# A change to a kernel

A Trainium2 kernel in raw Bass. Each change is traced through the code before it is run; then its result is given, and at the end why.

## The inputs

The reference program's inputs, by name, type and shape:

~~~text
dense_ctx: float32 [1024, 16]
ids: int32 [1024, 39]
tbl_0: float32 [12500, 16]
tbl_1: float32 [12500, 16]
tbl_2: float32 [125000, 16]
tbl_3: float32 [12500, 16]
tbl_4: float32 [1000, 16]
tbl_5: float32 [1250, 16]
tbl_6: float32 [1250, 16]
tbl_7: float32 [12500, 16]
tbl_8: float32 [1250, 16]
tbl_9: float32 [12500, 16]
tbl_10: float32 [125000, 16]
tbl_11: float32 [125000, 16]
tbl_12: float32 [12500, 16]
tbl_13: float32 [1000, 16]
tbl_14: float32 [125000, 16]
tbl_15: float32 [125000, 16]
tbl_16: float32 [125000, 16]
tbl_17: float32 [1000, 16]
tbl_18: float32 [125000, 16]
tbl_19: float32 [1250, 16]
tbl_20: float32 [1250, 16]
tbl_21: float32 [12500, 16]
tbl_22: float32 [1000, 16]
tbl_23: float32 [1000, 16]
tbl_24: float32 [1000, 16]
tbl_25: float32 [1000, 16]
tbl_26: float32 [12500, 16]
tbl_27: float32 [125000, 16]
tbl_28: float32 [1250, 16]
tbl_29: float32 [125000, 16]
tbl_30: float32 [1000, 16]
tbl_31: float32 [1250, 16]
tbl_32: float32 [1000, 16]
tbl_33: float32 [12500, 16]
tbl_34: float32 [12500, 16]
tbl_35: float32 [12500, 16]
tbl_36: float32 [1250, 16]
tbl_37: float32 [1250, 16]
tbl_38: float32 [125000, 16]
W_top1: float32 [400, 512]
b_top1: float32 [512]
W_top2: float32 [512, 256]
b_top2: float32 [256]
W_top3: float32 [256, 1]
L0_rec_f0: float32 [1521, 128]
L0_rec_f1: float32 [4992, 128]
L0_rec_f2: float32 [4992, 128]
~~~

## The kernel

This version passes the check below. Parts that the changes do not touch are left out, as marked.

~~~python
import concourse.bass as bass
from concourse import mybir
from contextlib import ExitStack
FP32 = mybir.dt.float32
F32R = mybir.dt.float32r
I32 = mybir.dt.int32
ALU = mybir.AluOpType
ACT = mybir.ActivationFunctionType
AX = mybir.AxisListType
B, F, D, H = 1024, 39, 16, 128
N1, N2, ND = 512, 256, 16
P = 128
BLK_B = P // D
TILE_B = 4 * BLK_B
QUADS = B // P
# ... lines 16 to 29 stand in the diff
D_OPS = sum(min(4, F - 4 * q) for q in D_PIECES)
PARTS = 4 * len(A_PIECES)
# ... lines 32 to 38 stand in the diff
S_SUM = [x + 7 for x in S_PAIR]
S_G = [2, 12, 22, 32]
S_G_FIRST = [2, 12, 22, 38]
L3_STEP = 3
S_L3 = range(25, 25 + F // L3_STEP)
S_L3_COPY = 38
S_H1 = range(41, 41 + N1 // P)
S_RELU1 = range(45, 47)
S_H2 = range(50, 50 + N2 // P)
S_RELU2 = 52
# ... lines 49 to 61 stand in the diff
            return ctx.enter_context(nc.sbuf_tensor(name, shape, dt))
        def bank(name):
            return ctx.enter_context(nc.psum_tensor(name, [P, 512], FP32))
# ... lines 65 to 87 stand in the diff
        pairs_hi = [sb(f"pairs_hi{i}", [KPART, COLS], F32R) for i in range(2)]
        pairs_lo = [sb(f"pairs_lo{i}", [KPART, COLS], F32R) for i in range(2)]
        cur1_hi = [sb(f"cur1_hi{i}", [P, COLS], F32R) for i in range(2)]
        cur1_lo = [sb(f"cur1_lo{i}", [P, COLS], F32R) for i in range(2)]
# ... lines 92 to 98 stand in the diff
        h2 = sb("h2", [P, N2 // P, P])
        sum2, sum3 = h2[:, 0, :], h2[:, 1, :]
        y = sum1[0:1, :]
        pieces = [bank(f"pieces{i}") for i in range(BANKS)]
        xbank = bank("xbank")
        cur1_bank = bank("cur1_bank")
        gbank = bank("gbank")
        h_sums = [xbank[:, m * P:(m + 1) * P] for m in range(N1 // P)]
        h1_last = [pieces[m][:, 0:P] for m in range(N1 // P)]
        h2_last = [pieces[4][:, m * P:(m + 1) * P] for m in range(N2 // P)]
        w0_raw = partners[1][:, 0:2, :].rearrange("p j c -> p (j c)")[:, 0:PAIRK * H].rearrange(
            "p (k m) -> p k m", m=H)
        w0_swapped = partners[1][:, 2:4, :].rearrange("p j c -> p (j c)")[:, 0:PAIRK * H].rearrange(
            "p (k m) -> p k m", m=H)
        w1_raw = [(parts[i][:, 0:n, :], slice(i * PARTS * H, (i * PARTS + n) * H))
                  for i, n in ((0, PARTS), (1, F - PARTS))]
        shift_rows = G[0:F].rearrange("p t f b -> p (t f b)")[:, 0:PAIRK * KPART].rearrange(
            "p (k r) -> p k r", r=KPART)
        x_wide = t["x_wide"]
        const_loaded = sem("const_loaded")
        w0_loaded = sem("w0_loaded")
# ... lines 120 to 137 stand in the diff
        pairs_ready = sem("pairs_ready")
        pairs_hi_ready = sem("pairs_hi_ready")
        pairs_lo_ready = sem("pairs_lo_ready")
        pairs_used = sem("pairs_used")
        cur1_hi_ready = sem("cur1_hi_ready")
        cur1_lo_ready = sem("cur1_lo_ready")
        sum1_ready = sem("sum1_ready")
        l2d_ready = sem("l2d_ready")
        l2a_ready = sem("l2a_ready")
        acc_done = sem("acc_done")
        prod_done = sem("prod_done")
# ... lines 149 to 155 stand in the diff
        l3_copied = sem("l3_copied")
        h1_ready = sem("h1_ready")
        h1_copied = sem("h1_copied")
        h2_ready = sem("h2_ready")
        h2_copied = sem("h2_copied")
        y_ready = sem("y_ready")
        y_copied = sem("y_copied")
        out_stored = sem("out_stored")
        block = ctx.enter_context(nc.Block())
        def wait(eng, s, value):
            if not isinstance(value, int) or value > 0:
                eng.wait_ge(s, value)
        def value(eng, v):
            if not isinstance(v, int):
                eng.compute_val(v)
            return v
        def over_quads(eng, quad):
            quad(0, True, False)
            with eng.Fori(1, QUADS - 1) as u:
                quad(u, False, False)
# ... lines 176 to 186 stand in the diff
                         t["w0"][0:whole, :].rearrange("(k p) m -> p k m", p=KPART)).then_inc(w0_loaded, 16)
            sp.dma_start(w0_raw[0:LAST_ROWS, PAIRK - 1, :], t["w0"][whole:, :]).then_inc(w0_loaded, 16)
            sp.dma_start(w0_swapped[F:KPART, 0, :], t["w0_swapped"][0:KPART - F, :]).then_inc(w0_loaded, 16)
            sp.dma_start(w0_swapped[:, 1:PAIRK - 1, :], t["w0_swapped"][KPART - F:whole - F, :].rearrange(
# ... lines 191 to 252 stand in the diff
                pool.wait_ge(acc_done, (g + 1) * D_OPS)
                pool.tensor_tensor(v[:, 0:8], v[:, 0:8], v[:, 8:16], ALU.add).then_inc(tree_done, 1)
                pool.wait_ge(tree_done, g * TREE + 1)
                pool.tensor_tensor(v[:, 0:4], v[:, 0:4], v[:, 4:8], ALU.add).then_inc(tree_done, 1)
# ... lines 257 to 324 stand in the diff
                    f = 4 * q + r
# ... lines 326 to 336 stand in the diff
                wait(act, pairs_used, g - 1)
                nc.scalar.activation(pairs_hi[buf][0:rows, :], pairs[buf][0:rows, :], ACT.Copy
                                     ).then_inc(pairs_hi_ready, 1)
            def copy_cur1_hi(tile, i):
                act.wait_ge(pairs_used, (tile + 1) * PAIRK)
                wait(act, l2d_ready, (tile - 1) * 4 * len(D_PIECES))
                nc.scalar.activation(cur1_hi[i % 2][:], cur1_bank[:], ACT.Copy).then_inc(cur1_hi_ready, 1)
            def copy_g(u, n):
                g = u * BLOCKS + n
                act.wait_ge(g_ready, g + 1)
# ... lines 347 to 353 stand in the diff
                wait(act, y_ready, u)
                nc.scalar.activation(sum2.rearrange("p (t b) -> p t b", b=TILE_B), G[:, :, F, :], ACT.Copy)
                nc.scalar.activation(sum3, xbank[:, 0:P], ACT.Copy).then_inc(l3_copied, 1)
            def relu1(u, half, sums=h_sums):
                act.wait_ge(h1_ready, u + 1)
                wait(act, h2_ready, u)
                for m in range(half * N1 // P // 2, (half + 1) * N1 // P // 2):
                    last = nc.scalar.activation(h1[:, m, :], sums[m], ACT.Relu,
                                                bias=bt1[:, m:m + 1])
                last.then_inc(h1_copied, 1)
            def relu2(u, sums=h_sums):
                act.wait_ge(h2_ready, u + 1)
                act.wait_ge(h1_ready, u + 1)
                for m in range(N2 // P):
                    last = nc.scalar.activation(h2[:, m, :], sums[m], ACT.Relu,
                                                bias=bt2[:, m:m + 1])
                last.then_inc(h2_copied, 1)
            def copy_y(u):
                act.wait_ge(y_ready, u + 1)
                nc.scalar.activation(sum1[0:1, bass.ds(u * P, P)], xbank[0:1, 0:P], ACT.Copy).then_inc(y_copied, 1)
            act.wait_ge(w1_loaded, 2 * 16)
            for part, cols in w1_raw:
                last = nc.scalar.activation(w1_hi[:, cols], part.rearrange("p f m -> p (f m)"), ACT.Copy)
            last.then_inc(w1_hi_ready, 1)
            act.wait_ge(w0_summed, 1)
# ... lines 379 to 394 stand in the diff
                    for s in range(4 * PIECES):
                        n, q = 4 * i + s // PIECES, s % PIECES
                        if q in A_PIECES:
# ... lines 398 to 405 stand in the diff
                            elif not first:
                                copy_g(u - 1, BLOCKS + n - G_LAG)
                        at = 4 * PIECES * i + s
                        if not first:
                            if at == S_L3_COPY:
                                copy_l3(u - 1)
                            if at in S_RELU1:
                                relu1(u - 1, S_RELU1.index(at))
                            if at == S_RELU2:
# ... lines 415 to 422 stand in the diff
            u = QUADS - 1
            for n in range(BLOCKS - G_LAG, BLOCKS):
                copy_g(u, n)
            copy_l3(u)
            relu1(u, 0, h1_last)
# ... lines 428 to 431 left out
        def _(dve):
            def sum_piece(u, n, q):
                g, i = u * BLOCKS + n, D_PIECES.index(q)
                if i == 0:
                    dve.wait_ge(prod_done, g * len(A_PIECES) + 1)
                dve.wait_ge(l2d_ready, g * len(D_PIECES) + i + 1)
                src = pieces[(n * PIECES + q) % BANKS]
                for r in range(min(4, F - 4 * q)):
                    f, e = 4 * q + r, 4 * i + r
                    acc = parts[n % 2][:, r, :]
                    if i > 0 and r % 2 == 0:
                        dve.wait_ge(acc_done, g * D_OPS + min(e - 2, D_OPS))
                    nc.vector.scalar_tensor_tensor(acc, src[:, r * H:(r + 1) * H], x_cols[n // 4][:, n % 4, f:f + 1],
                                                   acc, ALU.mult, ALU.add).then_inc(acc_done, 1)
# ... lines 446 to 459 stand in the diff
                                        ALU.mult).then_inc(pairs_ready, 1)
            def take_pairs_low(tile, i, k):
                g, buf, rows = tile * PAIRK + k, (i * PAIRK + k) % 2, rows_of(k)
                dve.wait_ge(pairs_hi_ready, g + 1)
                wait(dve, pairs_used, g - 1)
                nc.vector.tensor_tensor(pairs_lo[buf][0:rows, :], pairs[buf][0:rows, :],
                                        pairs_hi[buf][0:rows, :].bitcast(FP32), ALU.subtract
                                        ).then_inc(pairs_lo_ready, 1)
            def take_cur1(tile, col, i):
# ... lines 469 to 471 left out
                nc.vector.tensor_reduce(sum1[:, bass.ds(col, TILE_B)],
                                        cur1_bank[:].rearrange("p (b d) -> p b d", d=D), AX.X, ALU.add
                                        ).then_inc(sum1_ready, 1)
            def add_last_parts():
                g, v, out4 = QUADS * BLOCKS - 1, parts[(BLOCKS - 1) % 2], tails[(BLOCKS - 1) % 2]
                dve.wait_ge(prod_done, (g + 1) * len(A_PIECES))
                dve.wait_ge(acc_done, (g + 1) * D_OPS)
                nc.vector.tensor_tensor(v[:, 0:8], v[:, 0:8], v[:, 8:16], ALU.add).then_inc(tree_done, 1)
                dve.wait_ge(tree_done, g * TREE + 1)
                nc.vector.tensor_tensor(v[:, 0:4], v[:, 0:4], v[:, 4:8], ALU.add).then_inc(tree_done, 1)
                dve.wait_ge(cur2_ready, g - 1)
                dve.wait_ge(tree_done, g * TREE + 2)
                nc.vector.tensor_tensor(out4[:], v[:, 0:4], v[:, 16:20], ALU.add).then_inc(tree_done, 1)
            def halve_tails(u, n):
                g, v = u * BLOCKS + n, tails[n % 2]
                dve.wait_ge(tree_done, (g + 1) * TREE)
                nc.vector.tensor_tensor(v[:, 0:2], v[:, 0:2], v[:, 2:4], ALU.add).then_inc(halved, 1)
            def finish_cur2(u, n):
                g, v = u * BLOCKS + n, tails[n % 2]
                wait(dve, g_ready, g - 1)
                dve.wait_ge(halved, g + 1)
                nc.vector.tensor_tensor(cur2[n % 2][:], v[:, 0], v[:, 1], ALU.add).then_inc(cur2_ready, 1)
# ... lines 494 to 496 left out
            for rows, ks in ((KPART, slice(0, PAIRK - 1)), (LAST_ROWS, slice(PAIRK - 1, PAIRK))):
                last = nc.vector.tensor_tensor(w0_raw[0:rows, ks, :], w0_raw[0:rows, ks, :], w0_swapped[0:rows, ks, :],
                                               ALU.add)
            last.then_inc(w0_summed, 1)
            dve.wait_ge(w0_hi_ready, 1)
            for rows, ks in ((KPART, slice(0, PAIRK - 1)), (LAST_ROWS, slice(PAIRK - 1, PAIRK))):
                last = nc.vector.tensor_tensor(w0_lo[0:rows, ks, :], w0_raw[0:rows, ks, :],
                                               w0_hi[0:rows, ks, :].bitcast(FP32), ALU.subtract)
            last.then_inc(w0_lo_ready, 1)
            dve.wait_ge(w1_hi_ready, 1)
            for part, cols in w1_raw:
                last = nc.vector.tensor_tensor(w1_lo[:, cols], part.rearrange("p f m -> p (f m)"),
                                               w1_hi[:, cols].bitcast(FP32), ALU.subtract)
            last.then_inc(w1_lo_ready, 1)
            make_first_pairs(0)
            for k in range(1, PAIRK):
                make_first_pairs(k)
                take_pairs_low(0, 0, k - 1)
            take_pairs_low(0, 0, PAIRK - 1)
            take_cur1(0, 0, 0)
            def quad(u, first, last):
                for i in range(TILES):
                    tile, more = u * TILES + i, not (last and i == TILES - 1)
                    for s in range(4 * PIECES):
# ... lines 521 to 523 left out
                        if q in (Q_HALVE, Q_FINISH):
# ... lines 525 to 527 left out
                            elif not first:
                                step(u - 1, BLOCKS + n - 2)
                        if more and s in S_PAIR:
                            make_pairs(tile + 1, i + 1, S_PAIR.index(s))
                        if more and s in S_LOW:
                            take_pairs_low(tile + 1, i + 1, S_LOW.index(s))
                        if more and s == S_SUM[-1] + 2:
                            take_cur1(tile + 1, (tile + 1) * TILE_B, i + 1)
            over_quads(dve, quad)
            halve_tails(QUADS - 1, BLOCKS - 2)
            finish_cur2(QUADS - 1, BLOCKS - 2)
            add_last_parts()
            halve_tails(QUADS - 1, BLOCKS - 1)
# ... lines 541 to 557 stand in the diff
            def sum_pairs(tile, i, k):
                g, buf, rows = tile * PAIRK + k, (i * PAIRK + k) % 2, rows_of(k)
                pe.wait_ge(pairs_lo_ready, g + 1)
                if k == 0:
                    wait(pe, cur1_lo_ready, tile)
                    wait(pe, sum1_ready, tile)
                hi, lo = pairs_hi[buf][0:rows, :], pairs_lo[buf][0:rows, :]
                nc.tensor.matmul(cur1_bank[:], w0_hi[0:rows, k, :], hi, start=k == 0, stop=False)
                nc.tensor.matmul(cur1_bank[:], w0_lo[0:rows, k, :], hi, start=False, stop=False)
                nc.tensor.matmul(cur1_bank[:], w0_hi[0:rows, k, :], lo, start=False, stop=k == PAIRK - 1
                                 ).then_inc(pairs_used, 1)
            def layer2_piece(u, n, q):
                width = min(4, F - 4 * q) * H
                dst = pieces[(n * PIECES + q) % BANKS]
                g, back = (u * BLOCKS + n, q - BANKS) if q >= BANKS else (u * BLOCKS + n - 1, q - BANKS + PIECES)
                if back in D_PIECES:
                    wait(pe, acc_done, g * D_OPS + min(4 * (D_PIECES.index(back) + 1), D_OPS))
                else:
                    wait(pe, prod_done, g * len(A_PIECES) + A_PIECES.index(back) + 1)
                lo, hi = cur1_lo[n // 4 % 2], cur1_hi[n // 4 % 2]
                cols = slice(n % 4 * P, (n % 4 + 1) * P)
                ws = slice(4 * q * H, 4 * q * H + width)
                nc.tensor.matmul(dst[:, 0:width], hi[:, cols], w1_hi[:, ws], start=True, stop=False)
                nc.tensor.matmul(dst[:, 0:width], hi[:, cols], w1_lo[:, ws], start=False, stop=False)
                nc.tensor.matmul(dst[:, 0:width], lo[:, cols], w1_hi[:, ws], start=False, stop=True
                                 ).then_inc(l2d_ready if q in D_PIECES else l2a_ready, 1)
# ... lines 584 to 597 stand in the diff
                    last.then_inc(l3_ready, 1)
            def top1_early(u, m, sums):
                dst, ms = sums[m], slice(m * P, (m + 1) * P)
# ... lines 601 to 607 stand in the diff
                last = nc.tensor.matmul(dst, wt1[:, 2, ms], sum3, start=False, stop=True)
                if m == N1 // P - 1:
                    last.then_inc(h1_ready, 1)
            def top2(u, m, sums=h_sums):
                pe.wait_ge(h1_copied, (u + 1) * 2)
                for k in range(N1 // P):
                    last = nc.tensor.matmul(sums[m], wt2[:, k, m * P:(m + 1) * P], h1[:, k, :],
                                            start=k == 0, stop=k == N1 // P - 1)
                if m == N2 // P - 1:
                    last.then_inc(h2_ready, 1)
            def top3(u):
                pe.wait_ge(h2_copied, u + 1)
                for k in range(N2 // P):
                    last = nc.tensor.matmul(xbank[0:1, 0:P], wt3[:, k:k + 1], h2[:, k, :], start=k == 0,
                                            stop=k == N2 // P - 1)
                last.then_inc(y_ready, 1)
            def warm_up(count, bank):
# ... lines 625 to 642 stand in the diff
                    shift_first(k + ahead)
# ... lines 644 to 661 stand in the diff
                            if n >= G_LAG:
                                make_g(u, n - G_LAG)
                            elif not first:
                                make_g(u - 1, BLOCKS + n - G_LAG)
# ... lines 666 to 672 stand in the diff
                                top1_early(u - 1, S_H1.index(at), h_sums)
                                top1_late(u - 1, S_H1.index(at), h_sums)
                            if at in S_H2:
                                top2(u - 1, S_H2.index(at))
                            if at == S_Y:
                                top3(u - 1)
            over_quads(pe, quad)
            u = QUADS - 1
            pe.wait_ge(cur1_lo_ready, QUADS * TILES)
            pe.wait_ge(sum1_ready, QUADS * TILES)
            warm_up(4, cur1_bank)
            make_g(u, BLOCKS - 3)
            warm_up(4, cur1_bank)
            make_g(u, BLOCKS - 2)
            pe.wait_ge(acc_done, QUADS * BLOCKS * D_OPS)
            pe.wait_ge(prod_done, QUADS * BLOCKS * len(A_PIECES))
            for m in range(N1 // P):
                top1_early(u, m, h1_last)
            warm_up(5, cur1_bank)
            make_g(u, BLOCKS - 1)
            for step in range(F // L3_STEP):
                layer3(u, step, QUADS * TILES)
            pe.wait_ge(l3_copied, u + 1)
            for m in range(N1 // P):
# ... lines 697 to 700 left out
def kernel(**inputs):
    import numpy as np
    import concourse.bacc as bacc
    from concourse.bass_utils import run_bass_kernel_spmd
    i = np.arange(F)
# ... lines 706 to 735 stand in the diff
~~~

## The check

Each version is built for the chip and then run in the instruction-level simulator with its race detector on. The run must end, and the outputs must be finite and agree with the reference within bounds. A version can fail by a data race, a semaphore race, a deadlock, NaN or inf, wrong values, a read of memory that it has not written, or a refusal by the build. The simulator fills memory that was never written with NaN and refuses most reads of bytes that still belong to an earlier tile. The race detector takes semaphore waits and drains, with what follows from them, as order. Queue order serves between TensorE's matmuls and transposes, except in the row-tile case below; on another engine it does not order a compute instruction's write after an earlier compute instruction's read, whatever the distance. It also counts as data races, when nothing orders them, two engines on one PSUM bank and 32-partition quadrant, reads included; two matmuls from different row tiles of one tiling mode into one bank and quadrant; and two Pool instructions in which different Q7 cores both read or both write the same 16 partitions, the cores being counted from each operand's start partition. A wait on an engine's compute instruction covers its earlier compute instructions. Most reads of SBUF or PSUM bytes last written under another tensor's name are refused, padding included.

## Change 1, to the kernel above

~~~diff
--- before.py
+++ after.py
@@ -16,14 +16,14 @@
 TILES, BLOCKS = 4, 16
 COLS = 4 * P
 REP = 3
-ONE = REP * F
-ROW = ONE + 1
 FX = F + 1
 KPART = REP * F
 SHIFTS = F // 2 + 1
 PAIRK = (SHIFTS + REP - 1) // REP
 LAST_ROWS = (SHIFTS - REP * (PAIRK - 1)) * F
 XT_ROWS = 2 * F
+X_STEP = XT_ROWS
+X_LOADS, WIDE_STORES, DIAG_LOADS = 1, 3, BLK_B
 PIECES = 10
 A_PIECES = [0, 2, 4, 6, 8]
 D_PIECES = [1, 3, 5, 7, 9]
@@ -32,7 +32,6 @@
 WARM_UP = 14
 TREE = 3
 BANKS = 5
-S_T = [14, 20, 30, 20]
 S_PAIR = [3 + 4 * k for k in range(PAIRK)]
 S_HIGH = [x + 1 for x in S_PAIR]
 S_LOW = [x + 2 for x in S_PAIR]
@@ -49,13 +48,13 @@
 S_Y = 55
 G_LAG = 3
 Q_HALVE, Q_FINISH = 7, 8
-GATHER_BLOCKS = 14
-EARLY = 7
-AHEAD = 27
-S_ROWS = [7, 11, 15]
+FIELDS = 4
+GATHERS = (F + FIELDS - 1) // FIELDS
+WIDE = F + 20
+S_X = [14, 20, 30, 20]
 def rows_of(k):
     return KPART if k < PAIRK - 1 else LAST_ROWS
-def cin_kernel(nc, t, tables, out):
+def cin_kernel(nc, t, out):
     ctx = ExitStack()
     with ctx:
         def sb(name, shape, dt=FP32):
@@ -65,23 +64,22 @@
         def sem(name):
             return ctx.enter_context(nc.semaphore(name))
         ident = sb("ident", [P, P])
-        blockmask = sb("blockmask", [P, BLK_B])
         w0_hi = sb("w0_hi", [KPART, PAIRK, H], F32R)
         w0_lo = sb("w0_lo", [KPART, PAIRK, H], F32R)
         w1_hi = sb("w1_hi", [P, F * H], F32R)
         w1_lo = sb("w1_lo", [P, F * H], F32R)
         w2 = sb("w2", [P, F, H])
-        wt1 = sb("wt1", [P, 3, N1])
-        wt1_dense = sb("wt1_dense", [ND, N1])
+        wt1 = sb("wt1", [P, 4, N1])
         wt2 = sb("wt2", [P, N1 // P, N2])
         wt3 = sb("wt3", [P, N2 // P])
         bt1 = sb("bt1", [P, N1 // P])
         bt2 = sb("bt2", [P, N2 // P])
-        dense = sb("dense", [ND, B])
-        ids = sb("ids", [P, QUADS, F], I32)
-        emb = sb("emb", [P, F, D])
-        emb_rows = sb("emb_rows", [P, D, ROW])
-        x_cols = [sb(f"x_cols{i}", [P, 4, ROW]) for i in range(TILES)]
+        dense = sb("dense", [P, B])
+        ids = sb("ids", [P, B // TILE_B, GATHERS], I32)
+        first_row = sb("first_row", [P, GATHERS], I32)
+        rows = [sb(f"rows{i}", [P, GATHERS], I32) for i in range(2)]
+        emb = [sb(f"emb{i}", [P, GATHERS, D]) for i in range(2)]
+        x_cols = [sb(f"x_cols{i}", [P, 4, FX]) for i in range(TILES)]
         x_rep = [sb(f"x_rep{i}", [KPART, COLS]) for i in range(2)]
         partners = [sb(f"partners{i}", [KPART, PAIRK, COLS]) for i in range(2)]
         pairs = [sb(f"pairs{i}", [KPART, COLS]) for i in range(2)]
@@ -92,7 +90,7 @@
         parts = [sb(f"parts{i}", [P, PARTS, H]) for i in range(2)]
         tails = [sb(f"tails{i}", [P, 4, H]) for i in range(2)]
         cur2 = [sb(f"cur2_{i}", [P, H]) for i in range(2)]
-        x_diag = [sb(f"x_diag{i}", [P, FX, BLK_B]) for i in range(2)]
+        x_diag = [sb(f"x_diag{i}", [P, 4, BLK_B, FX]) for i in range(2)]
         G = sb("G", [P, TILES, FX, TILE_B])
         sum1 = sb("sum1", [P, B])
         h1 = sb("h1", [P, N1 // P, P])
@@ -120,18 +118,19 @@
         w1_loaded = sem("w1_loaded")
         top_loaded = sem("top_loaded")
         ids_loaded = sem("ids_loaded")
+        first_row_loaded = sem("first_row_loaded")
         zeros_set = sem("zeros_set")
         w0_summed = sem("w0_summed")
         w0_hi_ready = sem("w0_hi_ready")
         w0_lo_ready = sem("w0_lo_ready")
         w1_hi_ready = sem("w1_hi_ready")
         w1_lo_ready = sem("w1_lo_ready")
-        gathered = sem("gathered")
-        rows_copied = sem("rows_copied")
+        gathered = [sem(f"gathered{i}") for i in range(2)]
+        rows_ready = sem("rows_ready")
         ones_set = sem("ones_set")
-        x_loaded = [sem(f"x_loaded{i}") for i in range(TILES)]
+        x_rep_loaded = [sem(f"x_rep_loaded{i}") for i in range(2)]
         transposed = sem("transposed")
-        x_rep_ready = sem("x_rep_ready")
+        x_cols_ready = sem("x_cols_ready")
         first_partners = sem("first_partners")
         wide_stored = sem("wide_stored")
         partners_loaded = [sem(f"partners_loaded{i}") for i in range(2)]
@@ -149,7 +148,8 @@
         tree_done = sem("tree_done")
         halved = sem("halved")
         cur2_ready = sem("cur2_ready")
-        x_diag_ready = sem("x_diag_ready")
+        diag_cleared = sem("diag_cleared")
+        x_diag_loaded = [sem(f"x_diag_loaded{i}") for i in range(2)]
         g_ready = sem("g_ready")
         g_copied = sem("g_copied")
         l3_ready = sem("l3_ready")
@@ -176,11 +176,11 @@
             quad(QUADS - 1, False, True)
         @block.sync
         def _(sp):
-            sp.dma_start(ids[:], t["ids"].rearrange("(u p) f -> p u f", p=P)).then_inc(ids_loaded, 16)
+            sp.dma_start(ids[:], t["ids"]).then_inc(ids_loaded, 16)
+            sp.dma_start(first_row[:], t["first_row"]).then_inc(first_row_loaded, 16)
             for part, cols in w1_raw:
                 sp.dma_start(part, t["w1"][cols, :].rearrange("(f g) m -> g f m", g=H)).then_inc(w1_loaded, 16)
             sp.dma_start(ident[:], t["ident"]).then_inc(const_loaded, 16)
-            sp.dma_start(blockmask[:], t["blockmask"]).then_inc(const_loaded, 16)
             sp.dma_start(shift_rows, t["shift_rows"]).then_inc(const_loaded, 16)
             whole = KPART * (PAIRK - 1)
             sp.dma_start(w0_raw[:, 0:PAIRK - 1, :],
@@ -191,62 +191,80 @@
                 "(k p) m -> p k m", p=KPART)).then_inc(w0_loaded, 16)
             sp.dma_start(w0_swapped[0:LAST_ROWS, PAIRK - 1, :], t["w0_swapped"][whole - F:, :]
                          ).then_inc(w0_loaded, 16)
-            sp.dma_start(w2[:], t["w2"].rearrange("(f g) m -> g f m", g=H)).then_inc(top_loaded, 16)
-            sp.dma_start(wt1[:], t["wt1"][0:3 * P, :].rearrange("(k p) n -> p k n", p=P)).then_inc(top_loaded, 16)
-            sp.dma_start(wt1_dense[:], t["wt1"][3 * P:3 * P + ND, :]).then_inc(top_loaded, 16)
-            sp.dma_start(wt2[:], t["wt2"].rearrange("(k p) n -> p k n", p=P)).then_inc(top_loaded, 16)
-            sp.dma_start(wt3[:], t["wt3"]).then_inc(top_loaded, 16)
-            sp.dma_start(bt1[:], t["bt1"]).then_inc(top_loaded, 16)
-            sp.dma_start(bt2[:], t["bt2"]).then_inc(top_loaded, 16)
-            sp.dma_start(dense[:], t["dense"]).then_inc(top_loaded, 16)
-            def load_tile(u, i):
-                copied = value(sp, u + 1)
-                diag_used = value(sp, (u - 1) * BLOCKS + 4 * (i + 1))
-                weighed = value(sp, ((u - 1) * BLOCKS + 4 * (i + 1)) * len(A_PIECES))
-                wait(sp, x_diag_ready, diag_used)
-                wait(sp, prod_done, weighed)
-                wait(sp, rows_copied, copied)
-                for j in range(4):
-                    first = i * TILE_B + j * BLK_B
-                    sp.dma_start(x_cols[i][:, j, :], emb_rows[first:first + BLK_B]).then_inc(x_loaded[i], 16)
-            def spread_tile(tile, i):
-                copied, stored = value(sp, tile + 1), value(sp, tile * 16)
-                used = value(sp, (tile - 1) * PAIRK)
-                sp.wait_ge(x_rep_ready, copied)
-                sp.dma_start(x_wide[bass.ds(tile, 1), :, :].rearrange("o r c -> (o r) c"), x_rep[i % 2][0:XT_ROWS, :]
-                             ).then_inc(wide_stored, 16)
+            def store_tile(tile, i):
+                gathers = value(sp, (tile - i % 2) * GATHERS * 8 + GATHERS * 16)
+                flat = x_wide[bass.ds(tile, 1), :, :]
+                src = emb[i % 2]
+                sp.wait_ge(gathered[i % 2], gathers)
+                whole = bass.AP(flat.tensor, flat.offset, [[D, P], [FIELDS * COLS, GATHERS], [1, D]])
+                sp.dma_start(whole, src[:]).then_inc(wide_stored, 16)
+                some = bass.AP(flat.tensor, flat.offset + (F + 1) * COLS, [[D, (FIELDS - 1) * TILE_B], [1, D]])
+                sp.dma_start(some, src[TILE_B:P, 0, :]).then_inc(wide_stored, 16)
+                more = bass.AP(flat.tensor, flat.offset + (F + FIELDS) * COLS, [[D, P], [FIELDS * COLS, 4], [1, D]])
+                sp.dma_start(more, src[:, 1:5, :]).then_inc(wide_stored, 16)
+            def load_x(tile, i):
+                stored = value(sp, (tile + 1) * WIDE_STORES * 16)
+                used, turned = value(sp, (tile - 1) * PAIRK), value(sp, tile - 1)
                 wait(sp, pairs_ready, used)
+                wait(sp, x_cols_ready, turned)
                 sp.wait_ge(wide_stored, stored)
+                first = x_wide[bass.ds(tile, 1), 0:F, :].rearrange("o r c -> (o r) c")
+                for r in range(REP):
+                    sp.dma_start(x_rep[i % 2][r * F:(r + 1) * F, :], first).then_inc(x_rep_loaded[i % 2], 16)
+            def load_partners(tile, i):
                 for r in range(REP):
                     steps = len(range(r, SHIFTS, REP))
                     first = x_wide[bass.ds(tile, 1), r:r + F, :].rearrange("o r c -> (o r) c")
                     src = bass.AP(first.tensor, first.offset, [[COLS, F], [REP * COLS, steps], [1, COLS]])
                     sp.dma_start(partners[i % 2][r * F:(r + 1) * F, 0:steps, :], src
                                  ).then_inc(partners_loaded[i % 2], 16)
-            load_tile(0, 0)
-            load_tile(0, 1)
+            def load_diag(tile, i):
+                turned, used = value(sp, tile + 1), value(sp, (tile - 1) * 4)
+                sp.wait_ge(x_cols_ready, turned)
+                wait(sp, g_ready, used)
+                for b in range(BLK_B):
+                    at = slice(b * D, (b + 1) * D)
+                    sp.dma_start(x_diag[i % 2][at, :, b, :], x_cols[i][at]).then_inc(x_diag_loaded[i % 2], 16)
+            store_tile(0, 0)
+            load_x(0, 0)
+            sp.dma_start(w2[:], t["w2"].rearrange("(f g) m -> g f m", g=H)).then_inc(top_loaded, 16)
+            sp.dma_start(wt1[:], t["wt1"].rearrange("(k p) n -> p k n", p=P)).then_inc(top_loaded, 16)
+            sp.dma_start(wt2[:], t["wt2"].rearrange("(k p) n -> p k n", p=P)).then_inc(top_loaded, 16)
+            sp.dma_start(wt3[:], t["wt3"]).then_inc(top_loaded, 16)
+            sp.dma_start(bt1[:], t["bt1"]).then_inc(top_loaded, 16)
+            sp.dma_start(bt2[:], t["bt2"]).then_inc(top_loaded, 16)
+            sp.dma_start(dense[:], t["dense"]).then_inc(top_loaded, 16)
+            store_tile(1, 1)
+            load_x(1, 1)
             sp.wait_ge(w0_lo_ready, 1)
-            spread_tile(1, 1)
+            load_partners(1, 1)
+            sp.wait_ge(diag_cleared, 2)
+            load_diag(0, 0)
             def quad(u, first, last):
-                load_tile(u, 2)
-                spread_tile(u * TILES + 2, 2)
-                load_tile(u, 3)
-                spread_tile(u * TILES + 3, 3)
-                if not last:
-                    load_tile(u + 1, 0)
-                    load_tile(u + 1, 1)
-                    spread_tile((u + 1) * TILES, 0)
-                    spread_tile((u + 1) * TILES + 1, 1)
+                for i in range(TILES):
+                    tile, ahead = u * TILES + i, not (last and i >= TILES - 2)
+                    if ahead:
+                        store_tile(tile + 2, (i + 2) % TILES)
+                        load_x(tile + 2, (i + 2) % TILES)
+                        load_partners(tile + 2, (i + 2) % TILES)
+                    if not (last and i == TILES - 1):
+                        load_diag(tile + 1, (i + 1) % TILES)
             over_quads(sp, quad)
             sp.wait_ge(y_copied, QUADS)
             sp.dma_start(out, y).then_inc(out_stored, 16)
             sp.wait_ge(out_stored, 16)
         @block.gpsimd
         def _(pool):
-            def gather(u, f):
+            def find_rows(tile, i):
+                wait(pool, gathered[i % 2], value(pool, (tile - i % 2) * GATHERS * 8))
+                wait(pool, wide_stored, value(pool, (tile - 1) * WIDE_STORES * 16))
+                pool.tensor_tensor(rows[i % 2][:], ids[:, bass.ds(tile, 1), :].rearrange("p o j -> p (o j)"),
+                                   first_row[:], ALU.add).then_inc(rows_ready, 1)
+                pool.wait_ge(rows_ready, value(pool, tile + 1))
+            def gather(tile, i, j):
                 pool.indirect_dma_start(
-                    emb[:, f, :], None, tables[f],
-                    bass.IndirectOffsetOnAxis(ap=next_ids[:, f:f + 1], axis=0)).then_inc(gathered, 16)
+                    emb[i % 2][:, j, :], None, t["table"],
+                    bass.IndirectOffsetOnAxis(ap=rows[i % 2][:, j:j + 1], axis=0)).then_inc(gathered[i % 2], 16)
             def add_parts(u, n):
                 g, v, out4 = u * BLOCKS + n, parts[n % 2], tails[n % 2]
                 pool.wait_ge(prod_done, (g + 1) * len(A_PIECES))
@@ -257,68 +275,41 @@
                 wait(pool, cur2_ready, g - 1)
                 pool.wait_ge(tree_done, g * TREE + 2)
                 pool.tensor_tensor(out4[:], v[:, 0:4], v[:, 16:20], ALU.add).then_inc(tree_done, 1)
-            def make_x_diag(u, n):
-                g = u * BLOCKS + n
-                wait(pool, g_ready, g - 1)
-                x = x_cols[n // 4][:, n % 4, ONE - F:ONE + 1]
-                pool.tensor_tensor(x_diag[n % 2][:], x.unsqueeze(2).to_broadcast([P, FX, BLK_B]),
-                                   blockmask[:].unsqueeze(1).to_broadcast([P, FX, BLK_B]), ALU.mult
-                                   ).then_inc(x_diag_ready, 1)
-            next_ids = sb("next_ids", [P, F], I32)
-            ids_moved = sem("ids_moved")
-            def move_ids(u):
-                pool.tensor_copy(next_ids[:], ids[:, u, :]).then_inc(ids_moved, 1)
-                pool.wait_ge(ids_moved, u + 1)
-            pool.memset(emb_rows[:, :, ONE:ONE + 1], 1.0).then_inc(ones_set, 1)
             pool.wait_ge(ids_loaded, 16)
-            move_ids(0)
-            for f in range(F):
-                gather(0, f)
-            pool.wait_ge(gathered, F * 16)
-            pool.wait_ge(rows_copied, 1)
-            move_ids(1)
-            for f in range(AHEAD):
-                gather(1, f)
+            pool.wait_ge(first_row_loaded, 16)
+            for tile in range(2):
+                find_rows(tile, tile)
+                for j in range(GATHERS):
+                    gather(tile, tile, j)
+                if tile == 0:
+                    for i in range(2):
+                        pool.memset(x_diag[i][:], 0.0).then_inc(diag_cleared, 1)
+                    for i in range(TILES):
+                        pool.memset(x_cols[i][:, :, F:FX], 1.0).then_inc(ones_set, 1)
+            find_rows(2, 2)
+            for j in range(GATHERS):
+                gather(2, 2, j)
+            find_rows(3, 3)
             def quad(u, first, last):
-                for n in range(0 if first else -EARLY, BLOCKS - EARLY):
-                    k = n + EARLY
-                    if first:
-                        shares = range(min(F, AHEAD + 2 * n), min(F, AHEAD + 2 * n + 2))
-                    elif k > 0 and not last:
-                        shares = range(min(F, F * (k - 1) // GATHER_BLOCKS), min(F, F * k // GATHER_BLOCKS))
-                    else:
-                        shares = ()
-                    for f in shares:
-                        gather(u + 1, f)
-                    add_parts(u, n)
-                    if k == 0 and not last:
-                        pool.wait_ge(gathered, (u + 1) * F * 16)
-                        pool.wait_ge(rows_copied, u + 1)
-                        move_ids(u + 1)
-                    make_x_diag(u, n)
-            pool.wait_ge(const_loaded, 3 * 16)
+                for n in range(BLOCKS):
+                    i, k = n // 4, n % 4
+                    tile = u * TILES + i + 3
+                    if not (last and i >= 1):
+                        for j in range(GATHERS * k // 4, GATHERS * (k + 1) // 4):
+                            gather(tile, i + 3, j)
+                    if k == 3 and not last:
+                        find_rows(tile + 1, i + 4)
+                    if not (last and n == BLOCKS - 1):
+                        add_parts(u, n)
             over_quads(pool, quad)
-            for n in range(BLOCKS - EARLY, BLOCKS - 1):
-                add_parts(QUADS - 1, n)
-                make_x_diag(QUADS - 1, n)
-            make_x_diag(QUADS - 1, BLOCKS - 1)
         @block.scalar
         def _(act):
-            def copy_rows(u, r):
-                if r == 0:
-                    act.wait_ge(gathered, (u + 1) * F * 16)
-                    for i in range(TILES):
-                        wait(act, x_loaded[i], u * 4 * 16)
-                last = nc.scalar.activation(emb_rows[:, :, r * F:(r + 1) * F], emb[:].rearrange("p f d -> p d f"),
-                                            ACT.Copy)
-                if r == REP - 1:
-                    last.then_inc(rows_copied, 1)
             def weigh_piece(u, n, q):
                 g, i = u * BLOCKS + n, A_PIECES.index(q)
                 k = g * len(A_PIECES) + i
                 if i == 0:
                     wait(act, tree_done, (g - 1) * TREE)
-                    act.wait_ge(x_loaded[n // 4], (u + 1) * 4 * 16)
+                    act.wait_ge(x_cols_ready, u * TILES + n // 4 + 1)
                 act.wait_ge(l2a_ready, k + 1)
                 src = pieces[(n * PIECES + q) % BANKS]
                 for r in range(4):
@@ -326,11 +317,15 @@
                     last = nc.scalar.activation(parts[n % 2][:, 4 * i + r, :], src[:, r * H:(r + 1) * H], ACT.Copy,
                                                 scale=x_cols[n // 4][:, n % 4, f:f + 1])
                 last.then_inc(prod_done, 1)
-            def copy_x_rep(tile, i):
+            def copy_x_cols(tile, i):
                 act.wait_ge(transposed, tile + 1)
-                wait(act, pairs_ready, (tile - 1) * PAIRK)
-                wait(act, wide_stored, (tile - 2) * 16)
-                nc.scalar.activation(x_rep[i % 2][:], xbank[0:KPART, :], ACT.Copy).then_inc(x_rep_ready, 1)
+                wait(act, acc_done, (tile - 3) * 4 * D_OPS)
+                if i >= 2:
+                    wait(act, x_diag_loaded[i % 2], (tile - i) // 2 * 16 * DIAG_LOADS)
+                else:
+                    wait(act, x_diag_loaded[i % 2], (tile - i - 2) // 2 * 16 * DIAG_LOADS)
+                src = xbank[:, 0:4 * X_STEP].rearrange("p (j f) -> p j f", f=X_STEP)
+                nc.scalar.activation(x_cols[i][:, :, 0:F], src[:, :, 0:F], ACT.Copy).then_inc(x_cols_ready, 1)
             def take_pairs_high(tile, i, k):
                 g, buf, rows = tile * PAIRK + k, (i * PAIRK + k) % 2, rows_of(k)
                 act.wait_ge(pairs_ready, g + 1)
@@ -347,7 +342,7 @@
                 if n == 0:
                     wait(act, l3_copied, u)
                 dst = G[:, n // 4, :, (n % 4) * BLK_B:(n % 4 + 1) * BLK_B]
-                nc.scalar.activation(dst, gbank[:, 0:FX * BLK_B].rearrange("p (f b) -> p f b", b=BLK_B),
+                nc.scalar.activation(dst, gbank[:, 0:FX * BLK_B].rearrange("p (b f) -> p f b", f=FX),
                                      ACT.Copy).then_inc(g_copied, 1)
             def copy_l3(u):
                 act.wait_ge(l3_ready, u + 1)
@@ -379,16 +374,13 @@
             nc.scalar.activation(w0_hi[:, 0:PAIRK - 1, :], w0_raw[:, 0:PAIRK - 1, :], ACT.Copy)
             nc.scalar.activation(w0_hi[0:LAST_ROWS, PAIRK - 1, :], w0_raw[0:LAST_ROWS, PAIRK - 1, :], ACT.Copy
                                  ).then_inc(w0_hi_ready, 1)
-            act.wait_ge(ones_set, 1)
-            for r in range(REP):
-                copy_rows(0, r)
-            copy_x_rep(0, 0)
-            copy_x_rep(1, 1)
+            act.wait_ge(ones_set, TILES)
+            copy_x_cols(0, 0)
             for k in range(PAIRK):
                 take_pairs_high(0, 0, k)
             copy_cur1_hi(0, 0)
             act.wait_ge(w1_lo_ready, 1)
-            act.wait_ge(top_loaded, 8 * 16)
+            act.wait_ge(top_loaded, 7 * 16)
             def quad(u, first, last):
                 for i in range(TILES):
                     tile, more = u * TILES + i, not (last and i == TILES - 1)
@@ -398,8 +390,8 @@
                             weigh_piece(u, n, q)
                         if more and s in S_HIGH:
                             take_pairs_high(tile + 1, i + 1, S_HIGH.index(s))
-                        if s == S_T[i] + 1 and not (last and i >= TILES - 2):
-                            copy_x_rep(tile + 2, i + 2)
+                        if more and s == S_X[i] + 1:
+                            copy_x_cols(tile + 1, (i + 1) % TILES)
                         if s - 1 in (S_G_FIRST if i == 0 else S_G):
                             if n >= G_LAG:
                                 copy_g(u, n - G_LAG)
@@ -415,8 +407,6 @@
                                 relu2(u - 1)
                             if at - 1 == S_Y:
                                 copy_y(u - 1)
-                        if i == 2 and s in S_ROWS and not last:
-                            copy_rows(u + 1, S_ROWS.index(s))
                         if more and s == S_SUM[-1] + 1:
                             copy_cur1_hi(tile + 1, i + 1)
             over_quads(act, quad)
@@ -446,14 +436,14 @@
             def make_pairs(tile, i, k):
                 g, buf, rows = tile * PAIRK + k, (i * PAIRK + k) % 2, rows_of(k)
                 if k == 0:
-                    dve.wait_ge(x_rep_ready, tile + 1)
+                    dve.wait_ge(x_rep_loaded[i % 2], (tile - i % 2) * 8 * REP + 16 * REP)
                     dve.wait_ge(partners_loaded[i % 2], (tile - i % 2) * 8 * REP + i % 2 * 16 * REP)
                 wait(dve, pairs_lo_ready, g - 1)
                 nc.vector.tensor_tensor(pairs[buf][0:rows, :], partners[i % 2][0:rows, k, :], x_rep[i % 2][0:rows, :],
                                         ALU.mult).then_inc(pairs_ready, 1)
             def make_first_pairs(k):
                 rows = rows_of(k)
-                dve.wait_ge(x_rep_ready, 1)
+                dve.wait_ge(x_rep_loaded[0], 16 * REP)
                 dve.wait_ge(first_partners, k + 1)
                 wait(dve, pairs_lo_ready, k - 1)
                 nc.vector.tensor_tensor(pairs[k % 2][0:rows, :], pieces[k % BANKS][0:rows, :], x_rep[0][0:rows, :],
@@ -541,17 +531,18 @@
             finish_cur2(QUADS - 1, BLOCKS - 1)
         @block.tensor
         def _(pe):
-            def transpose_x(tile, u, i, first=True):
-                pe.wait_ge(x_loaded[i], (u + 1) * 4 * 16)
-                wait(pe, x_rep_ready, tile)
-                if i == 3 and not first:
-                    pe.wait_ge(y_copied, u)
+            def transpose_x(tile, i, first=True):
+                pe.wait_ge(x_rep_loaded[i % 2], (tile - i % 2) * 8 * REP + 16 * REP)
+                wait(pe, x_cols_ready, tile)
+                if i == 2 and not first:
+                    pe.wait_ge(y_copied, (tile - i) // TILES)
                 for j in range(4):
-                    last = nc.tensor.transpose(xbank[0:KPART, j * P:(j + 1) * P], x_cols[i][:, j, 0:KPART], ident[:])
+                    last = nc.tensor.transpose(xbank[:, j * X_STEP:(j + 1) * X_STEP],
+                                               x_rep[i % 2][0:XT_ROWS, j * P:(j + 1) * P], ident[0:XT_ROWS, 0:XT_ROWS])
                 last.then_inc(transposed, 1)
             def shift_first(k):
                 if k == 0:
-                    pe.wait_ge(x_rep_ready, 1)
+                    pe.wait_ge(x_rep_loaded[0], 16 * REP)
                 wait(pe, pairs_ready, k - BANKS + 1)
                 nc.tensor.matmul(pieces[k % BANKS][0:rows_of(k), :], shift_rows[:, k, 0:rows_of(k)], x_rep[0][0:F, :],
                                  start=True, stop=True).then_inc(first_partners, 1)
@@ -584,14 +575,16 @@
             def make_g(u, n):
                 g = u * BLOCKS + n
                 pe.wait_ge(cur2_ready, g + 1)
-                pe.wait_ge(x_diag_ready, g + 1)
+                if n % 4 == 0:
+                    tile = u * TILES + n // 4
+                    pe.wait_ge(x_diag_loaded[n // 4 % 2], (tile - n // 4 % 2) * 8 * DIAG_LOADS + 16 * DIAG_LOADS)
                 wait(pe, g_copied, g)
-                nc.tensor.matmul(gbank[:, 0:FX * BLK_B], cur2[n % 2][:], x_diag[n % 2][:].rearrange("p f b -> p (f b)"),
+                nc.tensor.matmul(gbank[:, 0:FX * BLK_B], cur2[n % 2][:], x_diag[n // 4 % 2][:, n % 4].rearrange("p b f -> p (b f)"),
                                  start=True, stop=True).then_inc(g_ready, 1)
             def layer3(u, step, tiles):
                 if step == 0:
                     pe.wait_ge(g_copied, (u + 1) * BLOCKS)
-                    pe.wait_ge(x_rep_ready, tiles)
+                    pe.wait_ge(x_cols_ready, tiles)
                 for f in range(step * L3_STEP, (step + 1) * L3_STEP):
                     last = nc.tensor.matmul(xbank[:, 0:P], w2[:, f, :], G[:, :, f, :], start=f == 0, stop=f == F - 1)
                 if step == F // L3_STEP - 1:
@@ -601,7 +594,7 @@
                 if m == 0:
                     pe.wait_ge(sum1_ready, (u + 1) * TILES)
                 nc.tensor.matmul(dst, wt1[:, 0, ms], sum1[:, bass.ds(u * P, P)], start=True, stop=False)
-                nc.tensor.matmul(dst, wt1_dense[:, ms], dense[:, bass.ds(u * P, P)], start=False, stop=False)
+                nc.tensor.matmul(dst, wt1[:, 3, ms], dense[:, bass.ds(u * P, P)], start=False, stop=False)
             def top1_late(u, m, sums):
                 dst, ms = sums[m], slice(m * P, (m + 1) * P)
                 nc.tensor.matmul(dst, wt1[:, 1, ms], sum2, start=False, stop=False)
@@ -625,18 +618,16 @@
                 for _ in range(count):
                     nc.tensor.matmul(bank[:], w1_hi[:, 0:P], w1_hi[:, 0:512], start=True, stop=True)
             pe.wait_ge(w1_hi_ready, 1)
-            pe.wait_ge(gathered, F * 16)
+            pe.wait_ge(gathered[0], GATHERS * 16)
             warm_up(WARM_UP, pieces[0])
-            pe.wait_ge(const_loaded, 3 * 16)
-            transpose_x(0, 0, 0)
-            warm_up(4, pieces[0])
-            pe.wait_ge(w0_hi_ready, 1)
-            pe.wait_ge(w0_lo_ready, 1)
+            pe.wait_ge(const_loaded, 2 * 16)
             ahead = BANKS
             for k in range(ahead):
                 shift_first(k)
                 if k == 1:
-                    transpose_x(1, 0, 1)
+                    transpose_x(0, 0)
+            pe.wait_ge(w0_hi_ready, 1)
+            pe.wait_ge(w0_lo_ready, 1)
             for k in range(PAIRK):
                 sum_pairs(0, 0, k)
                 if k + ahead < PAIRK:
@@ -644,18 +635,17 @@
             warm_up(6, pieces[4])
             pe.wait_ge(w1_hi_ready, 1)
             pe.wait_ge(w1_lo_ready, 1)
-            pe.wait_ge(top_loaded, 8 * 16)
+            pe.wait_ge(top_loaded, 7 * 16)
             def quad(u, first, last):
                 for i in range(TILES):
                     tile, more = u * TILES + i, not (last and i == TILES - 1)
-                    nu, ni = (u, i + 2) if i < TILES - 2 else (u + 1, i + 2 - TILES)
                     pe.wait_ge(cur1_hi_ready, tile + 1)
                     pe.wait_ge(cur1_lo_ready, tile + 1)
                     for s in range(4 * PIECES):
                         n, q = 4 * i + s // PIECES, s % PIECES
                         layer2_piece(u, n, q)
-                        if s == S_T[i] and not (last and i >= TILES - 2):
-                            transpose_x(tile + 2, nu, ni, first)
+                        if more and s == S_X[i]:
+                            transpose_x(tile + 1, (i + 1) % TILES, first)
                         if more and s in S_SUM:
                             sum_pairs(tile + 1, i + 1, S_SUM.index(s))
                         if s in (S_G_FIRST if i == 0 else S_G):
@@ -666,7 +656,7 @@
                         at = 4 * PIECES * i + s
                         if not first:
                             if at in S_L3:
-                                layer3(u - 1, S_L3.index(at), u * TILES + 3)
+                                layer3(u - 1, S_L3.index(at), u * TILES + 2)
                             if at in S_H1:
                                 if at == S_H1[0]:
                                     pe.wait_ge(l3_copied, u)
@@ -706,30 +696,37 @@
     w0 = np.asarray(inputs["L0_rec_f0"])
     rows = np.concatenate([i * F + (i + s) % F for s in range(SHIFTS)])
     swapped = np.concatenate([(i + s) % F * F + i for s in range(1, SHIFTS)])
-    blockmask = np.repeat(np.eye(BLK_B, dtype=np.float32), D, axis=0)
+    field = np.minimum(np.arange(GATHERS * FIELDS), F) % F
+    tables = [np.asarray(inputs[f"tbl_{f}"]) for f in range(F)]
+    begins = np.concatenate([[0], np.cumsum([len(v) for v in tables])[:-1]]).astype(np.int32)
+    by_field = np.asarray(inputs["ids"]).reshape(B // TILE_B, TILE_B, F)[:, :, field]
+    ids = by_field.reshape(B // TILE_B, TILE_B, GATHERS, FIELDS).transpose(3, 1, 0, 2).reshape(P, B // TILE_B, GATHERS)
+    first_row = np.repeat(begins[field].reshape(GATHERS, FIELDS).T, TILE_B, axis=0)
+    wt1 = np.zeros((4 * P, N1), np.float32)
+    wt1[0:3 * P + ND] = np.asarray(inputs["W_top1"])
+    dense = np.zeros((P, B), np.float32)
+    dense[0:ND] = np.asarray(inputs["dense_ctx"]).T
     k, row = np.arange(PAIRK)[:, None], np.arange(KPART)[None, :]
     source = (row % F + REP * k + row // F) % F
     shift_rows = (np.arange(F)[:, None, None] == source).astype(np.float32)
     def by_partition(v):
         return np.ascontiguousarray(np.asarray(v).reshape(-1, P).T)
     arrays = {
-        "ids": np.asarray(inputs["ids"]),
+        "ids": np.ascontiguousarray(ids), "first_row": np.ascontiguousarray(first_row),
         "w0": w0[rows], "w0_swapped": w0[swapped],
         "w1": np.asarray(inputs["L0_rec_f1"]), "w2": np.asarray(inputs["L0_rec_f2"]),
-        "wt1": np.asarray(inputs["W_top1"]), "bt1": by_partition(inputs["b_top1"]),
+        "wt1": wt1, "bt1": by_partition(inputs["b_top1"]),
         "wt2": np.asarray(inputs["W_top2"]), "bt2": by_partition(inputs["b_top2"]),
         "wt3": by_partition(inputs["W_top3"]),
-        "dense": np.ascontiguousarray(np.asarray(inputs["dense_ctx"]).T),
-        "ident": np.eye(P, dtype=np.float32), "blockmask": blockmask,
-        "shift_rows": shift_rows,
+        "dense": dense,
+        "ident": np.eye(P, dtype=np.float32),
+        "shift_rows": shift_rows, "table": np.concatenate(tables, axis=0),
     }
-    for f in range(F):
-        arrays[f"tbl_{f}"] = np.asarray(inputs[f"tbl_{f}"])
     nc = bacc.Bacc("TRN2", target_bir_lowering=False, num_devices=1)
     t = {k: nc.dram_tensor(f"in_{k}", v.shape, mybir.dt.from_np(v.dtype), kind="ExternalInput").ap()
          for k, v in arrays.items()}
-    t["x_wide"] = nc.dram_tensor("x_wide", (B // TILE_B, XT_ROWS, COLS), FP32, kind="Internal").ap()
+    t["x_wide"] = nc.dram_tensor("x_wide", (B // TILE_B, WIDE, COLS), FP32, kind="Internal").ap()
     out = nc.dram_tensor("out", (1, B), FP32, kind="ExternalOutput").ap()
-    cin_kernel(nc, t, [t[f"tbl_{f}"] for f in range(F)], out)
+    cin_kernel(nc, t, out)
     r = run_bass_kernel_spmd(nc, [{f"in_{k}": v for k, v in arrays.items()}], core_ids=[0])
     return r.results[0]["out"].reshape(B, 1)
~~~

### Trace

1. The diff in order.
- Constants: `X_STEP`=78, `WIDE_STORES`=3, `DIAG_LOADS`=8, `FIELDS`=4, `GATHERS`=10, `WIDE`=59, `S_X`=[14,20,30,20].
- Buffers: `blockmask`, `wt1_dense`, `emb_rows` and the single `emb` go; `wt1` has 4 chunks, `dense` 128 rows; `rows`, `emb`, `first_row` are new; `x_cols` is [P,4,40], `x_diag` [P,4,8,40].
- Semaphores: `gathered[2]`, `rows_ready`, `x_rep_loaded[2]`, `x_cols_ready`, `diag_cleared`, `x_diag_loaded[2]`, `first_row_loaded`.
- SP: `store_tile`, `load_x`, `load_partners`, `load_diag`.
- Pool: `find_rows`, new gathers, memsets; `make_x_diag` gone.
- ACT: `copy_x_cols`; new `copy_g` layout.
- DVE: `x_rep_loaded` waits.
- PE: `transpose_x` from `x_rep` into `xbank`; new `make_g`.
- Host: one table, rearranged ids, padded `wt1` and `dense`.

2. Space and counts. Removed per partition: 2496 (`emb`), 7552 (`emb_rows`), 4992 (`x_cols`), 2048 (`wt1_dense`). Added: 7680 (`x_diag`), 2048 (`wt1`), 1280 (`emb`) and small index buffers. The total shrinks. `const_loaded` has two loads, waited at 2*16. `top_loaded` has w2, wt1, wt2, wt3, bt1, bt2, dense: 7.

3. Host indices. Partition is field*32+b. `ids` becomes (4,32,32,10), that is [128,32,10], and `first_row` [128,10] repeats each start 32 times. Slot 39 is `min(39,39)%39`=0, so field 0. The Pool add is int32 on both inputs and output, exact according to the Trainium skill's GPSIMD page.

4. Is `x_wide` wholly written where it is read? `whole` puts partition p, gather j at (4j)*512+16p: rows 0 to 39, with row 39 equal to field 0. `some` starts at row 40 with partitions 32..127 of gather 0: fields 1 to 3, rows 40 to 42. `more` starts at row 43 with gathers 1..4: fields 4 to 19, rows 43 to 58. `load_partners` reaches at most row 38+19=57. All bytes are written, none twice.

5. Gather buffers. Each tile adds 160 to one parity. `store_tile` waits `(tile - i % 2)*80+160`: tile 0 160, tile 3 320, tile 31 2560. Could `gather(2,...)` overwrite `emb[0]` while it is stored? `find_rows(2,2)` waits `gathered[0]`≥160 and `wide_stored`≥48. Store 1 cannot supply those 48, because `load_x(0,0)` waits 48 on SP before `store_tile(1,1)`. Middle trip u=3, n=7: i=1, tile 16, gathers j 7..9, then `find_rows(17,5)`: parity 1, wait 16*80=1280, tiles 1..15 odd, eight of them, 1280. Last quad: only i=0 gathers, tile 31, whose rows came from `find_rows` at u=6, n=15. The reuse is ordered.

6. `x_rep`: `load_x(tile)` waits `pairs_ready` (tile-1)*7, and `x_cols_ready` tile-1, so the transpose of tile-2 has been copied. For tile 2 those also cover `shift_first`, since `make_first_pairs` waits `first_partners`. Loads add 48; readers wait (tile-p)*24+48: tile 0 48, tile 2 96. `partners` are reloaded after the same `pairs_ready` wait; tile 1 additionally sits behind `w0_lo_ready`, since `w0_raw` lies in `partners[1]`. The reader's count is 48 for tile 1, 48 for tile 2 and 96 for tile 3, matching the loads.

7. Transposes. Output is [128,78] at columns 78j, ending at 312 of 512; input is 78 loaded rows, identity 78x78. The copy takes the first 39 of each 78, and column f of block j is batch 8j+b, dim d on partition 16b+d. `xbank` is also used by layer 3 and the top layers: is there a bank conflict? In a quad, copies happen at 15, 61, 111, 141; layer 3 runs 25..37 after `x_cols_ready` 4u+2, which is tiles 4u and 4u+1 copied. The transpose at 60 has i=2 and waits `y_copied` (tile-2)//4=u. The others wait `x_cols_ready` tile. Every handover of the bank has a wait.

8. `x_cols[i]` rewritten by ACT for tile: old readers are ACT scales, DVE and the diagonal DMA. DVE: `acc_done` (tile-3)*4*D_OPS covers tile-4. DMA: need (tile-p-2)/2 loads of 128. i=2: tile-2 over 2; i=3: (tile-3)/2; i=0: (tile-2)/2; i=1: (tile-3)/2; all equal the code, such as tile 4: 128. ACT's own reads: are they ordered before the write, as queue order is not enough? `weigh_piece` in the preceding tile waited `tree_done` (g-1)*3, and the tree waits `prod_done` for all five pieces of a block; blocks of tile-4 are far below g-2. That question closes with this wait. The floor divisions act on register expressions that are multiples of two (or four); whether the builder lowers them no printed line shows.

9. New readers of `x_cols`: ACT waits `x_cols_ready`; DVE's `prod_done` wait follows an ACT piece behind it. The ones column comes from Pool; ACT waits `ones_set` 4 before its first copy, and SP waits ACT's copy.

10. `x_diag`: zeros first, SP waits `diag_cleared` 2. Each of eight DMAs writes 16 partitions, slot b, [16,4,40] on both sides. Reuse by tile waits `g_ready` (tile-1)*4, all products of tile-2. `make_g` waits at n%4==0 for (tile-p)*64+128: tile 0 128, tile 2 256, tile 31 2048. A later load cannot fill this count, since it starts after those products. The off-diagonal zeros are never overwritten. Columns are now b*40+f, and `copy_g` reads "p (b f) -> p f b" into G's [f,b]: consistent. Column 39 still carries ones.

11. Deadlock? SP at tile 1: `load_x(3)` needs 14 pairs, the last seven made during tile 0, and `load_diag(2)` needs `x_cols_ready` 3 (ACT at step 21 of tile 1) and `g_ready` 4 (PE at step 22). Tile 2's diagonals are first needed at its step 32. Pool's `find_rows(tile+4)` waits stores through tile+2, which SP issues at the start of its trip for tile, after only `g_ready` (tile-1)*4, reached in tile-1 or earlier. At start, Pool's `find_rows(3,3)` waits store 1, behind only gathers and store 0. No cycle appears. In the last quad SP stops stores at tile 31 and diagonals at 31; ACT copies reach 32, what final `layer3` waits for.

12. Top layers: `wt1[:,3]` against `dense` has zeros in rows 16 and up on both sides, so values hold. Pool's last `add_parts` is omitted for block 15, which DVE's `add_last_parts` does.

13. Weighing: no fault was found. The riskiest new access is ACT's rewrite of `x_cols` beside the diagonal DMAs, closed by the `x_diag_loaded` wait. What remains is builder handling of the symbolic division. The forecast is a pass.

Verdict before the run: it passes the check (chance of passing: 85 in 100).

### Result

The version passed the check.

## Why change 1 passed

A near version failed with a semaphore race:

~~~text
SemaphoreRace: Pool (I-537) increments semaphore 112:gathered from 160 to 176 and is not ordered after SP (I-64)'s wait for it >= 160, which can be met by Pool (I-499) (incremented it to 16), Pool (I-502) (incremented it to 32), Pool (I-505) (incremented it to 48), Pool (I-508) (incremented it to 64), Pool (I-511) (incremented it to 80), Pool (I-514) (incremented it to 96), Pool (I-517) (incremented it to 112), Pool (I-520) (incremented it to 128), Pool (I-523) (incremented it to 144), Pool (I-526) (incremented it to 160) and also by Pool (I-502) (incremented it to 32), Pool (I-505) (incremented it to 48), Pool (I-508) (incremented it to 64), Pool (I-511) (incremented it to 80), Pool (I-514) [cut]
~~~

From that version to this one:

~~~diff
--- before.py
+++ after.py
@@ -126,5 +126,5 @@
         w1_hi_ready = sem("w1_hi_ready")
         w1_lo_ready = sem("w1_lo_ready")
-        gathered = sem("gathered")
+        gathered = [sem(f"gathered{i}") for i in range(2)]
         rows_ready = sem("rows_ready")
         ones_set = sem("ones_set")
@@ -193,8 +193,8 @@
                          ).then_inc(w0_loaded, 16)
             def store_tile(tile, i):
-                gathers = value(sp, (tile + 1) * GATHERS * 16)
+                gathers = value(sp, (tile - i % 2) * GATHERS * 8 + GATHERS * 16)
                 flat = x_wide[bass.ds(tile, 1), :, :]
                 src = emb[i % 2]
-                sp.wait_ge(gathered, gathers)
+                sp.wait_ge(gathered[i % 2], gathers)
                 whole = bass.AP(flat.tensor, flat.offset, [[D, P], [FIELDS * COLS, GATHERS], [1, D]])
                 sp.dma_start(whole, src[:]).then_inc(wide_stored, 16)
@@ -257,5 +257,5 @@
         def _(pool):
             def find_rows(tile, i):
-                wait(pool, gathered, value(pool, (tile - 1) * GATHERS * 16))
+                wait(pool, gathered[i % 2], value(pool, (tile - i % 2) * GATHERS * 8))
                 wait(pool, wide_stored, value(pool, (tile - 1) * WIDE_STORES * 16))
                 pool.tensor_tensor(rows[i % 2][:], ids[:, bass.ds(tile, 1), :].rearrange("p o j -> p (o j)"),
@@ -265,5 +265,5 @@
                 pool.indirect_dma_start(
                     emb[i % 2][:, j, :], None, t["table"],
-                    bass.IndirectOffsetOnAxis(ap=rows[i % 2][:, j:j + 1], axis=0)).then_inc(gathered, 16)
+                    bass.IndirectOffsetOnAxis(ap=rows[i % 2][:, j:j + 1], axis=0)).then_inc(gathered[i % 2], 16)
             def add_parts(u, n):
                 g, v, out4 = u * BLOCKS + n, parts[n % 2], tails[n % 2]
@@ -619,5 +619,5 @@
                     nc.tensor.matmul(bank[:], w1_hi[:, 0:P], w1_hi[:, 0:512], start=True, stop=True)
             pe.wait_ge(w1_hi_ready, 1)
-            pe.wait_ge(gathered, GATHERS * 16)
+            pe.wait_ge(gathered[0], GATHERS * 16)
             warm_up(WARM_UP, pieces[0])
             pe.wait_ge(const_loaded, 2 * 16)
~~~

It holds most narrowly where Pool keeps two tiles of gathers in flight while SP waits to store the first. In the near version every gather incremented one `gathered`. `find_rows(1, 1)` had no positive count to wait for, so the first of Pool's gathers for tile 1 took the count from 160 to 176, ordered neither after SP's wait for >= 160 nor after tile 0's ten increments. The message lists different sets of increments that can meet that wait.

The Trainium skill's DMA page gives the hazard: two DMAs in flight on one semaphore can fill a count before the first has fully landed. It asks for one semaphore per in-flight slot.

The passing line is `gathered = [sem(f"gathered{i}") for i in range(2)]`, with increments and waits indexed by `i % 2`. The next increments of `gathered[0]` come from tile 2. Before them `find_rows(2, 2)` waits `gathered[0]` >= (2-0)*10*8 = 160 and `wide_stored` >= 1*3*16 = 48. Tile 0's stores are issued only after SP's own wait of 160, and `load_x(0, 0)` waits for 48 before `store_tile(1, 1)`. So tile 2's increments follow both the full count and SP's wait. PE's `gathered[0]` wait for 160 can likewise be met only by tile 0's ten gathers.

On a chip. No chip run of this version is shown, and a pass in the simulator leaves that open.

The trace in hindsight. The forecast was right. Step 5 decided it: its parity counts and the 160 and 48 waits recount correctly, and they are what orders tile 2's increments. It asked only about overwriting `emb[0]`, though, and did not ask whether another tile's gathers could meet SP's wait. PE's moved wait was not examined, and step 13 ranked `x_cols` as the riskiest access.

Step 11 is false in "after only `g_ready` (tile-1)*4": SP first also passes `load_diag(tile)`'s `x_cols_ready` >= tile+1 and `load_x(tile+1)`'s `pairs_ready` >= tile*7, among other waits. Those two are met in the preceding trip or earlier, so no cycle follows.

The result settles step 8's doubt about floor division on register expressions: the build accepts it.

To carry over. When a change keeps two buffers of DMAs in flight, check for each wait whether the next buffer's increments of that semaphore are ordered after it or after the increments it counts; with one semaphore per buffer, find the wait that holds back the buffer's reuse.
